# A change to a kernel

A Trainium2 kernel in raw Bass. Each change is traced through the code before it is run; then its result is given, and at the end why.

## The inputs

From the reference program:

~~~python
kernel_name = 'mk_conv_seq_d2_conv_nchw96_r4_490bd8'
~~~

The reference program's inputs, by name, type and shape:

~~~text
x: float32 [4, 24, 64, 64]
L0_conv_rpb_table: float32 [225, 3]
L0_conv_qkv_w: float32 [72, 24]
L0_conv_qkv_b: float32 [72]
L0_conv_proj_w: float32 [24, 24]
L0_conv_proj_b: float32 [24]
L0_conv_norm1_g: float32 [24]
L0_conv_norm1_b: float32 [24]
L0_conv_norm2_g: float32 [24]
L0_conv_norm2_b: float32 [24]
L0_conv_pin_w: float32 [126, 24]
L0_conv_dw_w: float32 [126, 1, 3, 3]
L0_conv_pout_w: float32 [24, 63]
L1_conv_w1: float32 [24, 24]
L1_conv_b1: float32 [24]
L1_conv_g1: float32 [24]
L1_conv_be1: float32 [24]
L1_conv_m1: float32 [24]
L1_conv_v1: float32 [24]
L1_conv_wg: float32 [48, 48]
L1_conv_bg: float32 [48]
L1_conv_gg: float32 [48]
L1_conv_beg: float32 [48]
L1_conv_mg: float32 [48]
L1_conv_vg: float32 [48]
L1_conv_w2: float32 [24, 48]
L1_conv_b2: float32 [24]
L1_conv_g2: float32 [24]
L1_conv_be2: float32 [24]
L1_conv_m2: float32 [24]
L1_conv_v2: float32 [24]
L1_conv_wf1: float32 [96, 24]
L1_conv_bf1: float32 [96]
L1_conv_wf2: float32 [24, 96]
L1_conv_bf2: float32 [24]
~~~

## The kernel

This version passes the check below. Parts that the changes do not touch are left out, as marked.

~~~python
from contextlib import ExitStack
import concourse.bass as bass
from concourse import mybir
F32 = mybir.dt.float32
F32R = mybir.dt.float32r
ALU = mybir.AluOpType
ACT = mybir.ActivationFunctionType
AX = mybir.AxisListType
B, C, H, W = 4, 24, 64, 64
NT = H * W
WS, SHIFT = 8, 4
NH, HD = 3, 8
# ... lines 13 to 15 left out
F4 = 4 * C
CH = 512
NCH = NT // CH
WT = WS * WS
NREG = 4
KX = BC + 1 + NREG
TOK = CH // 128
# ... lines 23 to 44 left out
(X_B1, X_G1, X_BE1, X_M1, X_V1, X_B2, X_G2, X_BE2, X_M2, X_V2, X_BF2, X_BNEPS) = range(12)
PAD = 128
VW = 2 * HD + 2
RING = 4
def build(nc, xw, xt, feat, pack, out):
    scratch = nc.dram_tensor("scratch", [B, PAD + C * NT + PAD], F32, kind="Internal").ap()
    with ExitStack() as ctx:
        def sb(stack, name, shape, dt=F32):
            return stack.enter_context(nc.sbuf_tensor(name, shape, dt))
        def sem(name):
            return ctx.enter_context(nc.semaphore(name))
        psum = ctx.enter_context(nc.psum_tensor("psum", [128, 8 * 512], F32))
        def bank(n, cols=512):
            return psum[:, 512 * n:512 * n + cols]
# ... lines 59 to 80 left out
        def wt(name, c0=0, c1=None):
            r, c = PACK[name]
            a = PACK_AT[name]
            return pk[0:r, a + c0:a + (c if c1 is None else c1)]
        def vec(n):
            return wt("vecs", n, n + 1)
        def vec_x(n):
            return wt("vecs_x", n, n + 1)
        wca, wcb = wt("pina"), wt("pinb")
# ... lines 90 to 95 left out
        xs = sb(att, "xs", [KX, 2, CH])
# ... lines 97 to 101 left out
        gel = sb(late, "gel", [64, 4, CH])
# ... lines 103 to 105 left out
        gf = sb(late, "gf", [F4, 2, B, CH])
# ... lines 107 to 109 left out
        xj = sb(graph, "xj", [128, 4, CH])
        gg = sb(graph, "gg", [128, 2, 2, CH])
        near = sb(graph, "near", [128, 2, 8, W])
        yo = sb(graph, "yo", [128, 2, CH])
# ... lines 114 to 121 left out
        stacked = [sta[:, 1, :], stb[:, 1, :]]
        x_in = [sem(f"x_in{n}") for n in range(RING)]
        channels_in = [sem(f"channels_in{n}") for n in range(RING)]
# ... lines 125 to 131 stand in the diff
        roots_ready, folding, folded = sem("roots_ready"), sem("folding"), sem("folded")
        shift_made, shift_ready = sem("shift_made"), sem("shift_ready")
        sum_ready, mean_ready, cen_ready, sqr_ready, ssq_ready, var_ready, rstd_ready, xhat_ready, xs_turned, \
            xs_ready = (sem(n) for n in ("sum_ready", "mean_ready", "cen_ready", "sqr_ready", "ssq_ready", "var_ready",
                                         "rstd_ready", "xhat_ready", "xs_turned", "xs_ready"))
        x1_turned, sum2_ready, cen2_ready, sqr2_ready, ssq2_ready, var2_ready, rstd2_ready = (
            sem(n) for n in ("x1_turned", "sum2_ready", "cen2_ready", "sqr2_ready", "ssq2_ready", "var2_ready",
                             "rstd2_ready"))
        root_ready = sem("root_ready")
        gained_ready, norm2_ready, y_ready = sem("gained_ready"), sem("norm2_ready"), sem("y_ready")
        y_stored = [sem(f"y_stored{par}") for par in range(2)]
        x1_stored = [sem(f"x1_stored{par}") for par in range(2)]
        q_made, k_made, stq_ready, kmv_ready = (sem(n) for n in ("q_made", "k_made", "stq_ready", "kmv_ready"))
        v_made, val_ready = sem("v_made"), sem("val_ready")
        scores_made, max_ready, diff_ready, turned, probs_ready, mixed = (
            sem(n) for n in ("scores_made", "max_ready", "diff_ready", "turned", "probs_ready", "mixed"))
        rz_ready, ot_ready, out_turned, mt_ready, projected, x1s_ready = (
            sem(n) for n in ("rz_ready", "ot_ready", "out_turned", "mt_ready", "projected", "x1s_ready"))
        bordered, edged = ([sem(f"{name}{n}") for n in range(2)] for name in ("bordered", "edged"))
        pads_in, stack_in = sem("pads_in"), [[sem(f"stack_in{n}{b}") for b in range(B)] for n in range(2)]
        conv_made, gelu_ready, gated_ready = sem("conv_made"), sem("gelu_ready"), sem("gated_ready")
        pout_made, x2_ready, w1_made, h_ready = sem("pout_made"), sem("x2_ready"), sem("w1_made"), sem("h_ready")
        h_doubled = sem("h_doubled")
        gg_ready, gf_ready, x1_zeroed = sem("gg_ready"), sem("gf_ready"), sem("x1_zeroed")
        hpart_ready, hmin_ready = sem("hpart_ready"), sem("hmin_ready")
        rows_ready = sem("rows_ready")
        hcopied, hall_ready = sem("hcopied"), sem("hall_ready")
        near_ready, xj_ready, wg_made = sem("near_ready"), sem("xj_ready"), sem("wg_made")
        w2_made, x3_ready, wf1_made, wf2_made, yo_ready = (
            sem(n) for n in ("w2_made", "x3_ready", "wf1_made", "wf2_made", "yo_ready"))
        xj_in = [[sem(f"xj_in{n}{a}") for a in range(2)] for n in range(4)]
        stored = [sem(f"stored{par}") for par in range(2)]
        last_stored = [sem(f"last_stored{n}") for n in range(2)]
        S1, T1, S2, T2, SG, TG, BF = 0, 1, 2, 3, 4, 5, 6
        R1, RG, R2, ONE, SPARE = 9, 10, 11, 12, 13
        def col(n, rows=128):
            return small[0:rows, n:n + 1]
        def wait(eng, s, count):
            if isinstance(count, int) and count <= 0:
                return
            eng.wait_ge(s, count)
        def chunk(buf, n):
            return buf[:, bass.ts(n, CH)]
        def own_rows(p):
            return slice(64 * p, 64 * p + 64)
        def other_rows(p):
            return slice(64 * (1 - p), 64 * (1 - p) + 64)
        def identity_of(p, par):
            rows = other_rows(p)
            dst = stq[rows, par, p].rearrange("k w (j q) -> k (w j) q", q=WT)
            return dst, wt("eye", rows.start, rows.stop)[rows].unsqueeze(1).to_broadcast([64, 2 * WS, WT])
        def positions_of(p, par):
            rows = other_rows(p)
            dst = kmv[rows, par, p].rearrange("k w h n -> k w (h n)")
            return dst, wt("rpb")[rows].unsqueeze(1).to_broadcast([64, WS, NH * WT])
        def keys_of(p, h, par, at=7, w0=0, w1=WS):
            rows = own_rows(p)
            return (kmv[rows, par, p, w0:w1, h, :],
                    bank(at, WT * (w1 - w0))[rows].rearrange("k (w n) -> k w n", n=WT), wt("scales", h, h + 1)[rows])
        def queries_of(r, par, at=6, w0=0, w1=WS):
            p, j = divmod(r, 2)
            rows = slice(32 * r, 32 * r + 32)
            return (stq[rows, par, p, w0:w1, WT * j:WT * j + WT],
                    bank(at, WT * (w1 - w0))[rows].rearrange("k (w n) -> k w n", n=WT), wt("scales", 3, 4)[rows])
# ... lines 196 to 198 left out
        def y_count(par, b):
            return 16 * (1 if par else 3) * (b + 1)
        def x1_count(par, b):
            return 16 * 5 * (b + 1)
        def store_y(queue, m):
            b, i = divmod(m, 2)
            queue.wait_ge(y_ready, m + 1)
            tokens = scratch[b, PAD:PAD + C * NT].rearrange("(t c) -> t c", c=C)
            def rows_of(row, groups):
                part = tokens[W * row:W * (row + 8 * groups)]
                return part.rearrange("(g p k) c -> p g (k c)", g=groups, k=TOK)
# ... lines 210 to 212 left out
            if i:
                queue.dma_start(rows_of(32 - SHIFT, 4), ytok[:, 1]).then_inc(done, 16)
            else:
                queue.dma_start(rows_of(8 - SHIFT, 3), ytok[:, 0, 1:4]).then_inc(done, 16)
                queue.dma_start(half_of(H - SHIFT), ytok[0:64, 0, 0]).then_inc(done, 16)
                queue.dma_start(half_of(0), ytok[64:128, 0, 0]).then_inc(done, 16)
        def load_stack(queue, b, n):
            c0, c1 = STACKS[n]
            for y in range(3):
                src = scratch[b]
                off = PAD + (y - 1) * W - 1 + c0 * NT
                src = bass.AP(src.tensor, src.offset + off, [[NT, c1 - c0], [1, 3], [1, NT]])
                queue.dma_start(stack(n, b)[y:RS:3], src).then_inc(stack_in[n][b], 16)
# ... lines 226 to 238 stand in the diff
        def conv_bank(u):
            return u % 4 if u < LATE else u % 2
        def bank_free(u):
            return u - 3 if u < LATE else u - 1
# ... lines 243 to 255 stand in the diff
            queue.wait_ge(xj_ready, c + 1)
            for d in range(2):
                own, other = 64 * a + 32 * d, 64 * a + 32 * (1 - d)
                queue.dma_start(chunk(stacked[d], c)[other:other + C], xj[own:own + C, c % 4, :])\
                    .then_inc(xj_in[c % 4][a], 16)
# ... lines 261 to 265 left out
        def _(sp):
            p0, p1, p2, p3 = PACK_LOADS
            def load_tokens(m):
                if m >= RING:
                    sp.wait_ge(cen_ready, m - RING + 1)
                sp.dma_start(xtok[:, m % RING], xt[:, GR * C * m:GR * C * (m + 1)]).then_inc(x_in[m % RING], 16)
            def load_channels(m):
                if m >= RING:
                    sp.wait_ge(x1s_ready, m - RING + 1)
                sp.dma_start(xin[:, m % RING], chunk(xw, m)).then_inc(channels_in[m % RING], 16)
            def store_x1(m):
                b, i = divmod(m, 2)
                sp.wait_ge(x1s_ready, m + 1)
                if m == 0:
                    sp.wait_ge(x1_zeroed, 1)
                pair, j = divmod(b, 2)
                for g in range(4):
                    src = x1s[C * g:C * g + C, i]
                    def half(h):
                        return x1[64 * h + 32 * j:64 * h + 32 * j + C, pair]
                    if g == 0:
                        sp.dma_start(half(1 - i)[:, H // 2 - SHIFT:H // 2], src[:, 0:SHIFT]).then_inc(x1_stored[i], 16)
                        sp.dma_start(half(i)[:, 0:8 - SHIFT], src[:, SHIFT:8]).then_inc(x1_stored[i], 16)
                    else:
                        sp.dma_start(half(i)[:, 8 * g - SHIFT:8 * g + 8 - SHIFT], src).then_inc(x1_stored[i], 16)
            def wait_for_y(b):
                for par in range(2):
                    sp.wait_ge(y_stored[par], y_count(par, b))
            load_tokens(0)
            sp.dma_start(pk[:, p0:p1], pack[:, p0:p1]).then_inc(first_in, 16)
            sp.dma_start(xs[BC:KX, :, :], feat.rearrange("k (i n) -> k i n", i=2)).then_inc(rows_in, 16)
            sp.dma_start(pk[:, p1:p2], pack[:, p1:p2]).then_inc(rpb_in, 16)
            load_tokens(1)
            load_tokens(2)
            sp.dma_start(pk[:, p2:p3], pack[:, p2:p3]).then_inc(weights_in, 16)
# ... lines 301 to 303 left out
            sp.dma_start(bass.AP(scratch.tensor, 0, [[2 * PAD + C * NT, B], [PAD + C * NT, 2], [1, PAD]]),
                         feat[1:2, 0:2 * B * PAD].rearrange("o (b e n) -> (o b) e n", b=B, e=2))\
                .then_inc(pads_in, 16)
            for m in range(NCH):
                if m + RING < NCH:
                    load_tokens(m + RING)
                if m >= 3:
                    store_y(sp, m - 3)
# ... lines 312 to 315 left out
                if m in (4, 6):
                    if m == 4:
                        sp.wait_ge(pads_in, 16)
                    b = m // 2 - 2
                    wait_for_y(b)
                    load_stack(sp, b, 0)
                    load_stack(sp, b, 1)
            store_y(sp, 5)
            wait_for_y(2)
            sp.wait_ge(scores_made, WS * NCH)
            load_stack(sp, 2, 0)
            load_stack(sp, 2, 1)
            store_x1(6)
            store_x1(7)
            wait_for_y(3)
            sp.wait_ge(conv_made, NCH)
            load_stack(sp, 3, 0)
# ... lines 333 to 344 stand in the diff
            g.memset(col(ONE, 128), 1.0).then_inc(one_ready, 1)
            g.memset(stq[:, 0], 0.0).then_inc(queries_zeroed, 1)
            g.memset(val[:], 0.0).then_inc(values_zeroed, 1)
# ... lines 348 to 350 left out
                l = g.memset(blocks[64 * w:64 * w + 64, :, 2 * HD + w:2 * HD + w + 1], 1.0)
            l.then_inc(value_ones, 1)
            pool.wait_ge(first_in, 16)
# ... lines 354 to 361 stand in the diff
            g.memset(power[:], -0.5)
            g.memset(mt[:], 1.0).then_inc(filled, 1)
            def centre(m):
# ... lines 365 to 377 left out
            def second_norm(m):
                b, par = divmod(m, 2)
                pool.wait_ge(cen2_ready, m + 1)
                g.tensor_tensor(gained[:, :, :], cen2[:, par],
                                wt("gain2").unsqueeze(1).to_broadcast([128, GR, C]), ALU.mult)\
# ... lines 383 to 388 left out
                g.tensor_tensor(cen2[:, par], gained[:, :, :],
                                rstd[:, 1, :].unsqueeze(2).to_broadcast([128, GR, C]), ALU.mult).then_inc(norm2_ready, 1)
                pool.wait_ge(norm2_ready, m + 1)
                if b:
                    pool.wait_ge(y_stored[par], y_count(par, b - 1))
                g.tensor_tensor(ytok[:, par].rearrange("p g (k c) -> p k g c", c=C),
                                cen2[:, par].rearrange("p (k g) c -> p k g c", g=4),
                                wt("shift2").unsqueeze(1).unsqueeze(1).to_broadcast([128, TOK, 4, C]), ALU.add)\
                    .then_inc(y_ready, 1)
            def edges(b):
                for n in range(2):
                    image = stack(n, b).rearrange("k (h w) -> k h w", w=W)
                    pool.wait_ge(stack_in[n][b], 48)
                    def mask(part, side):
                        return g.tensor_scalar(part, part, wt("edge", side, side + 1), None, ALU.mult)
# ... lines 404 to 412 left out
            for p in range(2):
                l = g.tensor_copy(*identity_of(p, 1))
# ... lines 415 to 432 left out
            second_norm(7)
            edges(2)
            edges(3)
# ... lines 436 to 443 stand in the diff
                        pool.dma_start(*result_of(c, j, h)).then_inc(stored[c % 2], 16)
        @block.tensor
        def _(pe):
            mm = nc.tensor.matmul
            def first_qk():
                pe.wait_ge(xs_ready, 1)
                pe.wait_ge(rows_in, 16)
                for half in range(2):
                    part = slice(256 * half, 256 * half + 256)
                    mm(bank(FIRST_K[half], 256), wt("wk"), xs[:, 0, part], start=True, stop=True)                        .then_inc(first_k_made, 1)
                    mm(bank(FIRST_Q[half], 256), wt("wq"), xs[:, 0, part], start=True, stop=True)                        .then_inc(first_q_made, 1)
            def make_q(m):
                pe.wait_ge(xs_ready, m + 1)
                mm(bank(6), wt("wq"), xs[:, m % 2, :], start=True, stop=True).then_inc(q_made, 1)
            def make_k(m):
                wait(pe, x1s_ready, m - 2)
                mm(bank(7), wt("wk"), xs[:, m % 2, :], start=True, stop=True).then_inc(k_made, 1)
            def make_v(m, at=6):
                wait(pe, stq_ready, m)
                for t in range(TOK):
                    l = mm(bank(at)[:, BC * t:BC * t + BC], xs[:, m % 2, 128 * t:128 * t + 128], wt("wv"),
                           start=True, stop=True)
                l.then_inc(v_made, 1)
            def turn_xhat(m, at=6):
                pe.wait_ge(xhat_ready, m + 1)
                for k in range(TOK):
                    l = nc.tensor.transpose(bank(at)[0:BC, 128 * k:128 * k + 128], xhat[:, k, :], wt("eye"))
                l.then_inc(xs_turned, 1)
            def turn_x1(m):
                pe.wait_ge(x1s_ready, m + 1)
                at = x1_bank(m)
                rows = x1s[:, m % 2].rearrange("b r w -> b (r w)").rearrange("b (p k) -> b k p", k=TOK)
                for k in range(TOK):
                    l = nc.tensor.transpose(bank(at)[:, BC * k:BC * k + BC], rows[:, k, :],
                                            wt("eye", 0, BC)[0:BC])
                l.then_inc(x1_turned, 1)
            def scores(m, pair):
                t = 4 * m + pair
                if m == 0 and pair % 2 == 0:
                    pe.wait_ge(first_queries, pair // 2 + 1)
                    pe.wait_ge(first_keys, pair // 2 + 1)
                if m and pair == 0:
                    pe.wait_ge(stq_ready, m)
# ... lines 487 to 493 stand in the diff
                    for p in range(2):
                        l = mm(s[:, NH * WT * p:NH * WT * (p + 1)], stq[:, m % 2, p, 2 * pair + w, :],
                               kmv[:, m % 2, p, 2 * pair + w].rearrange("k h n -> k (h n)"), start=True, stop=True)
                    l.then_inc(scores_made, 1)
            def turn(t):
                pe.wait_ge(diff_ready, t + 1)
                wait(pe, probs_ready, t)
                for k in range(2 * NH):
                    l = nc.tensor.transpose(psum[:, 1024 + 128 * k:1024 + 128 * k + 128],
                                            diff[:, t % 2, k].rearrange("p w n -> p (w n)"), wt("eye"))
                l.then_inc(turned, 1)
            def mix(m, l):
                t, half = 4 * m + l, l // 2
                if l == 0:
                    pe.wait_ge(val_ready, m + 1)
                if l % 2 == 0:
                    wait(pe, ot_ready, 2 * m + half - 1)
                if l == 2:
                    wait(pe, cen2_ready, m - 1)
                pe.wait_ge(probs_ready, t + 1)
                o = bank(4 + half)
                for k in range(2 * NH):
                    p, h = divmod(k, NH)
                    at = VW * (6 * (l % 2) + k)
                    for j in range(2):
                        part = slice(128 * k + WT * j, 128 * k + WT * j + WT)
                        x = mm(o[WT * j:WT * j + WT, at:at + VW], pt[:, t % 2, part], val[:, m % 2, l, p, j, h, :],
                               start=True, stop=True)
                x.then_inc(mixed, 1)
            def turn_out(m):
                pe.wait_ge(ot_ready, 2 * m + 2)
                for k in range(TOK):
                    l = nc.tensor.transpose(bank(7)[0:BC, 128 * k:128 * k + 128], ot[:, m % 2, BC * k:BC * k + BC],
                                            wt("eye"))
                l.then_inc(out_turned, 1)
            def project(m):
                pe.wait_ge(mt_ready, m + 1)
                if m == 0:
                    pe.wait_ge(weights_in, 16)
                mm(bank(7)[0:BC], wt("wproj"), mt[:, :], start=True, stop=True).then_inc(projected, 1)
            def attend(m):
# ... lines 535 to 546 stand in the diff
                        make_v(m + 1)
                    if l == 1 and m >= 2 and not last:
                        pe.wait_ge(ot_ready, 2 * m)
                        turn_x1(m - 2)
                    if l == 0 and last:
                        pe.wait_ge(cen2_ready, m - 2)
                        turn_x1(m - 2)
                    if last:
# ... lines 555 to 572 left out
                    mix(m, l)
            pe.wait_ge(first_in, 16)
            turn_xhat(0)
            first_qk()
# ... lines 577 to 586 stand in the diff
            def convolve(u):
                b, c = place_of(u)
                if u % NCH == 0:
                    pe.wait_ge(edged[0], b + 1)
                    pe.wait_ge(edged[1], b + 1)
                wait(pe, gated_ready, bank_free(u))
                mm(bank(conv_bank(u)), wca, chunk(stack(0, b), c), start=True, stop=False)
                mm(bank(conv_bank(u)), wcb, chunk(stack(1, b), c), start=False, stop=True).then_inc(conv_made, 1)
            def gated_out(n):
                pe.wait_ge(gated_ready, gates_before_out(n))
                wait(pe, x2_ready, n)
                for h in range(2):
                    l = mm(bank(out_bank(n))[own_rows(h)], wt("pout"), chunk(gated, 4 * h + n % 4), start=True, stop=True)
# ... lines 600 to 607 stand in the diff
                pe.wait_ge(h_ready, c + 1)
                wait(pe, gg_ready, c)
                for a in range(2):
                    mm(bank(graph_bank(c) + a), wt("wgh")[own_rows(a)], chunk(stacked[0], c)[own_rows(a)], start=True, stop=False)
            def grapher_in_rest(c):
                pe.wait_ge(xj_ready, c + 1)
                for a in range(2):
                    l = mm(bank(graph_bank(c) + a), wt("wgx")[own_rows(a)], xj[own_rows(a), c % 4, :], start=False, stop=True)
                l.then_inc(wg_made, 1)
            def grapher_in(c):
                for a in range(2):
                    pe.wait_ge(xj_in[c % 4][a], 32 * (c // 4 + 1))
                wait(pe, gg_ready, c)
                for d in range(2):
                    for a in range(2):
                        l = mm(bank(graph_bank(c) + a)[own_rows(d)], wt("wg", 64 * d, 64 * d + 64)[own_rows(a)],
                               chunk(stacked[d], c)[own_rows(a)], start=True, stop=True)
                l.then_inc(wg_made, 1)
# ... lines 626 to 632 stand in the diff
                l.then_inc(w2_made, 1)
            def mlp_in(c, slots=range(B)):
                pe.wait_ge(x3_ready, c + 1)
                if c == 0:
                    pe.wait_ge(gg_ready, 4)
                    pe.wait_ge(x3_ready, 4)
                if c == 1:
                    pe.wait_ge(yo_ready, 1)
                wait(pe, gf_ready, 2 * (c - 1) + slots[-1] // 2 + 1)
                for b in slots:
                    rows = slice(32 * b, 32 * b + 32)
                    l = mm(bank(4 + b)[0:F4], wt("wf1")[rows], x_of(c)[rows], start=True, stop=True)
                l.then_inc(wf1_made, 1)
            def mlp_out(c, halves=(0, 1)):
                if c == 0:
                    pe.wait_ge(gf_ready, 2)
# ... lines 649 to 655 stand in the diff
                        l = mm(bank(result_bank(c))[32 * b:32 * b + 32], wt("wf2"), gf[:, c % 2, b, :],
# ... lines 657 to 662 stand in the diff
            convolve(1)
            project(7)
            convolve(2)
            pe.wait_ge(cen2_ready, NCH - 1)
            turn_x1(7)
            for u in range(3, B * NCH):
# ... lines 669 to 671 left out
                if u == 16:
                    mm(bank(7)[0:F4, 0:1], wt("wf1")[0:C], col(T2, C), start=True, stop=True).then_inc(shift_made, 1)
# ... lines 674 to 685 left out
                if u == LATE:
                    mlp_in(0)
                if u == LATE + 2:
                    mlp_out(0)
            gated_out(6)
            mlp_in(1)
# ... lines 692 to 694 left out
            mlp_in(2)
            mlp_out(1)
            grapher_in_first(4)
            mlp_out(2)
            grapher_in_rest(4)
            mlp_in(3)
            for c in range(4, NCH - 1):
                grapher_out(c)
                grapher_in(c + 1)
# ... lines 704 to 714 stand in the diff
            def square(k, m):
                centred, consumed, done = ((cen_ready, ssq_ready, sqr_ready), (cen2_ready, ssq2_ready, sqr2_ready))[k]
                act.wait_ge(centred, m + 1)
                wait(act, consumed, m)
                a(sqr[:, k], (cen2 if k else cen)[:, m % 2], ACT.Square).then_inc(done, 1)
            def take_xs(m, at=6):
                act.wait_ge(xs_turned, m + 1)
                wait(act, v_made, m - 1)
                a(xs[0:BC, m % 2, :], bank(at)[0:BC], ACT.Identity, bias=vec(V_N1B), scale=vec(V_N1G))\
                    .then_inc(xs_ready, 1)
            def take_q(m):
                act.wait_ge(q_made, m)
                wait(act, scores_made, WS * (m - 1))
                if m < 2:
                    act.wait_ge(queries_zeroed, m + 1)
                for r in range(4):
                    dst, src, own = queries_of(r, m % 2)
                    l = a(dst, src, ACT.Copy, scale=own)
                l.then_inc(stq_ready, 1)
            def take_first_q():
                act.wait_ge(queries_zeroed, 1)
                for half in range(2):
                    act.wait_ge(first_q_made, half + 1)
                    for r in range(4):
                        dst, src, own = queries_of(r, 0, FIRST_Q[half], 4 * half, 4 * half + 4)
                        l = a(dst, src, ACT.Copy, scale=own)
                    l.then_inc(first_queries, 1)
            def take_k(m, p):
                act.wait_ge(k_made, m)
                wait(act, scores_made, WS * (m - 1))
                for h in range(NH):
                    dst, src, own = keys_of(p, h, m % 2)
                    l = a(dst, src, ACT.Copy, scale=own)
                if p:
                    l.then_inc(kmv_ready, 1)
            def take_v(m, at=6):
                act.wait_ge(v_made, m + 1)
                wait(act, mixed, 4 * (m - 1))
                if m < 2:
                    act.wait_ge(value_ones, 1)
                for w in range(2):
                    rows = slice(64 * w, 64 * w + 64)
                    dst = val[rows, m % 2].rearrange("k t p j h c -> k (t p j h) c")[:, :, HD * w:HD * w + HD]
                    l = a(dst, bank(at)[rows, 0:TOK * BC].rearrange("k (x d) -> k x d", d=HD), ACT.Copy)
                l.then_inc(val_ready, 1)
            def take_out(m):
                act.wait_ge(out_turned, m + 1)
                wait(act, projected, m)
                if m == 0:
                    act.wait_ge(filled, 1)
                a(mt[0:BC, :], bank(7)[0:BC], ACT.Copy).then_inc(mt_ready, 1)
            def exps(t):
                act.wait_ge(turned, t + 1)
                wait(act, mixed, t - 1)
                a(pt[:, t % 2, :], psum[:, 1024:1024 + 768], ACT.Exp).then_inc(probs_ready, 1)
            def attend(m):
                last = m == NCH - 1
                for l in range(4):
                    if not last or l < 3:
                        exps(4 * m + l + 1)
                    if l == 0 and not last:
                        take_k(m + 1, 0)
                    if l == 1 and not last:
                        take_k(m + 1, 1)
                        take_v(m + 1)
                    if l == (1 if last else 2) and m >= 2:
                        square(1, m - 2)
                    if l == (1 if last else 2) and m >= 1:
# ... lines 783 to 795 left out
            a(col(R1), vec_x(X_V1), ACT.Sqrt, bias=vec_x(X_BNEPS))
            a(col(R2), vec_x(X_V2), ACT.Sqrt, bias=vec_x(X_BNEPS))
            a(col(RG), wt("vecs_g", 4, 5), ACT.Sqrt, bias=vec_x(X_BNEPS)).then_inc(roots_ready, 1)
            a(col(SPARE + 1, 128), col(ONE, 128), ACT.Exp)
# ... lines 800 to 812 stand in the diff
                attend(m)
            def normed(n, part):
                act.wait_ge(w1_made, n + 1)
                a(chunk(stacked[part], n), bank(first_bank(n)), ACT.Identity, bias=col(T1), scale=col(S1))\
                    .then_inc((h_ready, h_doubled)[part], 1)
            def gelu_c(u):
                act.wait_ge(conv_made, u + 1)
                wait(act, gated_ready, u - 3)
                a(gel[:, u % 4, :], bank(conv_bank(u))[0:64], ACT.Gelu).then_inc(gelu_ready, 1)
            def gelu_g(c):
                wait(act, w2_made, c - 1)
# ... lines 824 to 836 stand in the diff
            gelu_c(0)
            take_out(7)
            gelu_c(1)
            for u in range(2, B * NCH):
# ... lines 841 to 847 left out
                if u - 1 in OUT_AT:
                    for part in range(2):
                        normed(OUT_AT[u - 1], part)
                if 0 <= u - GRAPH_AT < 4:
                    gelu_g(u - GRAPH_AT)
                if u in (LATE, LATE + 1):
                    gelu_f(0, u - LATE)
            gelu_f(1, 0)
            gelu_f(1, 1)
            for n in (6, 7):
                for part in range(2):
                    normed(n, part)
            gelu_f(2, 0)
            gelu_f(2, 1)
            gelu_g(4)
            gelu_f(3, 0)
            gelu_f(3, 1)
            for c in range(4, NCH):
# ... lines 866 to 873 stand in the diff
            def add_up(k, m):
                if k == 0:
                    dve.wait_ge(x_in[m % RING], 16 * (m // RING + 1))
                    wait(dve, cen_ready, min(m, 2))
                    wait(dve, mean_ready, m - 2)
                    src, done = xtok[:, m % RING].rearrange("p (g c) -> p g c", c=C), sum_ready
                else:
                    dve.wait_ge(x1_turned, m + 1)
                    wait(dve, cen2_ready, m)
                    src, done = bank(x1_bank(m))[:, 0:TOK * BC].rearrange("p (g c) -> p g c", c=C), sum2_ready
                v.tensor_reduce(sums[:, k, :], src, AX.X, ALU.add).then_inc(done, 1)
                return src
            def centre(k, m):
                src = add_up(k, m)
                summed, done, dst = ((sum_ready, cen_ready, cen), (sum2_ready, cen2_ready, cen2))[k]
                if k:
                    wait(dve, y_ready, m - 1)
                dve.wait_ge(summed, m + 1)
                v.scalar_tensor_tensor(dst[:, m % 2], sums[:, k, :].unsqueeze(2).to_broadcast([128, GR, C]), -1.0 / C,
                                       src, ALU.mult, ALU.add).then_inc(done, 1)
            def variance(k, m):
# ... lines 895 to 897 left out
                v.tensor_reduce(squares[:, k, :], sqr[:, k], AX.X, ALU.add).then_inc(summed, 1)
                dve.wait_ge(summed, m + 1)
                wait(dve, rooted, m)
                v.tensor_scalar(var[:, k, :], squares[:, k, :], 1.0 / C, LN_EPS, ALU.mult, ALU.add).then_inc(done, 1)
# ... lines 902 to 908 left out
            def subtract_max(t):
                slot = t % 2
                wait(dve, turned, t - 1)
                for w in range(2):
                    groups = bank(w, 2 * NH * WT).rearrange("p (g n) -> p g n", n=WT)
                    dve.wait_ge(scores_made, 2 * t + w + 1)
                    v.tensor_reduce(mx[:, slot, w, :], groups, AX.X, ALU.max).then_inc(max_ready, 1)
                    dve.wait_ge(max_ready, 2 * t + w + 1)
                    l = v.tensor_tensor(diff[:, slot, :, w, :], groups,
                                        mx[:, slot, w, :].unsqueeze(2).to_broadcast([128, 2 * NH, WT]), ALU.subtract)
                l.then_inc(diff_ready, 1)
            def divide(m, half):
# ... lines 921 to 923 left out
                v.reciprocal(rz[:, half], o[:, :, 2 * HD:VW]).then_inc(rz_ready, 1)
                dve.wait_ge(rz_ready, g + 1)
                wait(dve, out_turned, m - 1)
                v.tensor_tensor(ot[:, m % 2, 2 * BC * half:2 * BC * (half + 1)]
                                .rearrange("p (n w d) -> p n w d", w=2, d=HD),
                                o[:, :, 0:2 * HD].rearrange("p n (w d) -> p n w d", d=HD),
                                rz[:, half].unsqueeze(3).to_broadcast([128, 12, 2, HD]), ALU.mult).then_inc(ot_ready, 1)
            def residual(m):
                b, par = divmod(m, 2)
                dve.wait_ge(projected, m + 1)
                dve.wait_ge(channels_in[m % RING], 16 * (m // RING + 1))
                if b:
                    dve.wait_ge(x1_stored[par], x1_count(par, b - 1))
                    dve.wait_ge(x1_turned, m - 1)
                src = bank(7)[0:BC].rearrange("p (w r s) -> p w r s", r=WS, s=WS)
                add = xin[:, m % RING].rearrange("p (w r s) -> p w r s", r=WS, s=WS)
# ... lines 940 to 946 left out
            def attend(m):
                last = m == NCH - 1
                def ahead(l):
                    if not last or l < 2:
                        subtract_max(4 * m + l + 2)
# ... lines 952 to 954 left out
                if last:
# ... lines 956 to 959 left out
                if last:
# ... lines 961 to 967 left out
                if last:
# ... lines 969 to 972 left out
                if not last and m >= 1:
                    residual(m - 1)
            def take_first_k(half):
                dve.wait_ge(first_k_made, half + 1)
                for p in range(2):
                    for h in range(NH):
                        dst, src, own = keys_of(p, h, 0, FIRST_K[half], 4 * half, 4 * half + 4)
                        l = v.tensor_scalar(dst, src, own, None, ALU.mult)
                l.then_inc(first_keys, 1)
            centre(0, 0)
# ... lines 983 to 995 stand in the diff
            dve.wait_ge(weights_in, 16)
            dve.wait_ge(roots_ready, 1)
            v.reciprocal(small[:, R1:R2 + 1], small[:, R1:R2 + 1]).then_inc(folding, 1)
            dve.wait_ge(folding, 1)
            norms = ((S1, R1, vec_x(X_G1), vec_x(X_B1), vec_x(X_M1), vec_x(X_BE1), T1),
                     (S2, R2, vec_x(X_G2), vec_x(X_B2), vec_x(X_M2), vec_x(X_BE2), T2),
                     (SG, RG, wt("vecs_g", 1, 2), wt("vecs_g", 0, 1), wt("vecs_g", 3, 4), wt("vecs_g", 2, 3), TG))
# ... lines 1003 to 1007 left out
            for s, r, gain, b0, average, beta, t in norms:
                l = v.scalar_tensor_tensor(col(t), col(t), col(s), beta, ALU.mult, ALU.add)
            v.tensor_tensor(wca, wca, wt("dwa"), ALU.mult)
            v.tensor_tensor(wcb, wcb, wt("dwb"), ALU.mult).then_inc(folded, 1)
            for m in range(1, NCH):
                attend(m)
            def gate(u):
# ... lines 1015 to 1018 left out
                v.tensor_tensor(gated[64 * (b % 2):64 * (b % 2) + 64, c * CH:(c + 1) * CH],
                                bank(conv_bank(u))[64:128], gel[:, u % 4, :], ALU.mult).then_inc(gated_ready, 1)
# ... lines 1021 to 1024 left out
            def parity_minima(n):
                first = n % 4 == 0
                dve.wait_ge(h_ready, n + 1)
                if n == 0:
                    for par in range(2):
                        dve.wait_ge(y_stored[par], y_count(par, B - 1))
                        dve.wait_ge(x1_stored[par], x1_count(par, B - 1))
# ... lines 1032 to 1034 left out
                part = hmin if first else hpart[:, n % 2]
# ... lines 1036 to 1043 left out
            def join_halves(pair):
                wait(dve, near_ready, 8 * pair)
                for h in range(2):
                    l = v.tensor_copy(hall[own_rows(h)], hmin[own_rows(1 - h)])
# ... lines 1048 to 1051 left out
            def nearest(c):
                par = c % 2
                if c == 4:
                    dve.wait_ge(wg_made, 1)
                elif c > 4:
                    for a in range(2):
                        dve.wait_ge(xj_in[c % 4][a], 32)
                if c >= 5:
                    dve.wait_ge(rows_ready, c + 1)
                wait(dve, xj_ready, c - 1)
                for q in range(2):
                    wm = wmin[:, 8 * c:8 * c + 8, :].rearrange("p (r q) x -> p q r x", q=2)[:, q]
                    v.tensor_tensor(near[:, par].rearrange("p (r q) (w x) -> p q r w x", q=2, x=2)[:, q],
                                    hall[:, q, :].rearrange("p (w x) -> p w x", x=2).unsqueeze(1)
                                    .to_broadcast([128, 4, W // 2, 2]),
                                    wm.unsqueeze(2).to_broadcast([128, 4, W // 2, 2]), ALU.min)\
                        .then_inc(near_ready, 1)
                dve.wait_ge(near_ready, 2 * (c + 1))
                v.tensor_tensor(xj[:, c % 4, :], chunk(stacked[0], c), near[:, par].rearrange("p r w -> p (r w)"),
                                ALU.subtract).then_inc(xj_ready, 1)
            def second_residual(n):
                dve.wait_ge(pout_made, n + 1)
                if n % 4 == 0:
                    for par in range(2):
                        dve.wait_ge(x1_stored[par], x1_count(par, 2 * (n // 4) + 1))
                v.tensor_tensor(x_of(n), bank(out_bank(n)), x_of(n), ALU.add).then_inc(x2_ready, 1)
            def add_shortcut(c):
# ... lines 1079 to 1088 stand in the diff
            variance(1, 6)
            gate(0)
            residual(7)
            gate(1)
# ... lines 1093 to 1096 left out
            for u in range(4, B * NCH):
                gate(u)
                if u == 17:
                    dve.wait_ge(shift_made, 1)
                    v.tensor_tensor(col(BF, F4), bank(7)[0:F4, 0:1], wt("bf1"), ALU.add).then_inc(shift_ready, 1)
# ... lines 1102 to 1105 left out
                if u == GRAPH_AT - 3:
                    join_halves(0)
                    nearest(0)
                    nearest(1)
                if u in (GRAPH_AT - 2, GRAPH_AT - 1):
                    nearest(u - GRAPH_AT + 4)
                if 0 <= u - GRAPH_AT - 1 < 4:
                    add_shortcut(u - GRAPH_AT - 1)
                if u == LATE + 3:
                    finish(0)
# ... lines 1116 to 1119 left out
            parity_minima(7)
            join_halves(1)
            nearest(4)
            nearest(5)
# ... lines 1124 to 1139 stand in the diff
    f = np.float32
    def stack_rows():
        return [(slice(3 * z + y, RS, 9), y, z) for y in range(3) for z in range(3)]
    x = np.roll(a["x"], (WS - SHIFT, -SHIFT), axis=(2, 3))
# ... lines 1144 to 1149 left out
    region = np.broadcast_to(2 * below + beyond, (2, 4, 2, WS, WS)).reshape(2 * CH)
    feat = np.zeros((1 + NREG, 2 * CH), f)
# ... lines 1152 to 1156 left out
    for b in range(B):
        rows = slice(C * b, C * b + C)
        p["wq"][rows, 32 * b:32 * b + C] = qkv_w[0:C].T
        p["wk"][rows, 32 * b:32 * b + C] = qkv_w[C:2 * C].T
        p["wv"][rows, rows] = qkv_w[2 * C:].T
        p["wq"][BC, 32 * b:32 * b + C] = qkv_b[0:C]
        p["wk"][BC, 32 * b:32 * b + C] = qkv_b[C:2 * C]
        p["wv"][BC, rows] = qkv_b[2 * C:]
# ... lines 1165 to 1181 left out
        cols = slice(64 * j, 64 * j + G2)
# ... lines 1183 to 1202 left out
    for part in range(2):
# ... lines 1204 to 1209 left out
    for rows, y, z in stack_rows():
# ... lines 1211 to 1225 left out
~~~

## The check

Each version is built for the chip and then run in the instruction-level simulator with its race detector on. The run must end, and the outputs must be finite and agree with the reference within bounds. A version can fail by a data race, a semaphore race, a deadlock, NaN or inf, wrong values, a read of memory that it has not written, or a refusal by the build. The simulator fills memory that was never written with NaN and refuses most reads of bytes that still belong to an earlier tile.

## Change 1, to the kernel above

~~~diff
--- before.py
+++ after.py
@@ -125,7 +125,7 @@
         rows_in, first_in, rpb_in, weights_in = (sem(n) for n in ("rows_in", "first_in", "rpb_in", "weights_in"))
         queries_zeroed, values_zeroed, value_ones, consts_ready, filled = (
             sem(n) for n in ("queries_zeroed", "values_zeroed", "value_ones", "consts_ready", "filled"))
-        rpb_ready = sem("rpb_ready")
+        identities_ready, rpb_ready = sem("identities_ready"), sem("rpb_ready")
         positions_ready, one_ready = sem("positions_ready"), sem("one_ready")
         first_k_made, first_q_made, first_keys, first_queries = (
             sem(n) for n in ("first_k_made", "first_q_made", "first_keys", "first_queries"))
@@ -226,13 +226,14 @@
         out_rows = out.rearrange("b c h w -> (b c) (h w)")
         def x_of(c):
             return x1[:, c // 4, 8 * (c % 4):8 * (c % 4) + 8].rearrange("p r w -> p (r w)")
-        def result_of(c, j, h):
+        def result_of(c, j, h, cols=slice(0, CH)):
             b, n = 2 * (c // 4) + j, 4 * h + c % 4
             rows = 64 * h + 32 * j
-            return out_rows[C * b:C * b + C, n * CH:(n + 1) * CH], yo[rows:rows + C, c % 2, :]
-        def store_last(queue, j, h):
-            queue.wait_ge(yo_ready, NCH + h)
-            queue.dma_start(*result_of(NCH - 1, j, h)).then_inc(last_stored[j], 16)
+            return out_rows[C * b:C * b + C, n * CH + cols.start:n * CH + cols.stop], yo[rows:rows + C, c % 2, cols]
+        LAST = (slice(0, CH // 2), slice(CH // 2, CH))
+        def store_last(queue, j, q):
+            queue.wait_ge(yo_ready, NCH + 1 + q)
+            queue.dma_start(*result_of(NCH - 1, j, 1, LAST[q])).then_inc(last_stored[j], 16)
         OUT_AT = {16 * (n // 4) + 10 + 2 * (n % 4): n for n in range(NCH - 2)}
         GRAPH_AT = 21
         LATE = 26
@@ -243,13 +244,13 @@
         def out_bank(n):
             return 4 if n < 4 else 2 if n < NCH - 1 else 1
         def first_bank(n):
-            return 5 if n < 4 else 3 if n < NCH - 1 else 2
+            return 5 if n < 4 else 2 if n == NCH - 2 else 3
         def graph_bank(c):
             return 6 if c < 4 else 0
         def w2_bank(c):
             return 4 if c < 4 else 2
         def result_bank(c):
-            return (4, 3, 2, 3)[c] if c < 4 else 3
+            return (4, 2, 3, 3)[c] if c < 4 else 3
         def gates_before_out(n):
             return 16 * (n // 4) + 10 + 2 * (n % 4)
         def place_xj(queue, c, a):
@@ -333,12 +334,14 @@
             load_stack(sp, 3, 1)
             for c in (1, 2, 3, 5, 6, 7):
                 place_xj(sp, c, 0)
-            store_last(sp, 0, 0)
-            store_last(sp, 1, 0)
-            store_last(sp, 0, 1)
+            sp.wait_ge(yo_ready, NCH)
+            for j in range(2):
+                sp.dma_start(*result_of(NCH - 1, j, 0)).then_inc(last_stored[j], 16)
+            for q in range(2):
+                store_last(sp, 0, q)
             for par in range(2):
                 sp.wait_ge(stored[par], 16 * B * (NCH // 2 - par))
-                sp.wait_ge(last_stored[par], 32)
+                sp.wait_ge(last_stored[par], 48)
         @block.gpsimd
         def _(pool):
             g = nc.gpsimd
@@ -354,8 +357,12 @@
             pool.wait_ge(queries_zeroed, 1)
             pool.wait_ge(value_ones, 1)
             for p in range(2):
-                g.tensor_copy(*identity_of(p, 0))
+                l = g.tensor_copy(*identity_of(p, 0))
+            l.then_inc(identities_ready, 1)
+            pool.wait_ge(identities_ready, 1)
             pool.wait_ge(rpb_in, 16)
+            g.tensor_copy(*positions_of(0, 0)).then_inc(rpb_ready, 1)
+            pool.wait_ge(rpb_ready, 1)
             g.tensor_copy(*positions_of(1, 0)).then_inc(consts_ready, 1)
             pool.wait_ge(consts_ready, 1)
             g.memset(stq[:, 1], 0.0).then_inc(queries_zeroed, 1)
@@ -436,8 +443,11 @@
             for c in (1, 2, 3):
                 place_xj(pool, c, 1)
             for c in range(NCH - 1):
-                if c in (1, 3, 4):
-                    place_xj(pool, 5 if c == 1 else c + 3, 1)
+                if c == 1:
+                    place_xj(pool, 5, 1)
+                if c == 3:
+                    place_xj(pool, 6, 1)
+                    place_xj(pool, 7, 1)
                 pool.wait_ge(yo_ready, c + 1)
                 for j in range(2):
                     for h in range(2):
@@ -487,7 +497,7 @@
                     pe.wait_ge(kmv_ready, m)
                 if m < 2 and pair == 0:
                     pe.wait_ge(consts_ready, m + 1)
-                    pe.wait_ge((rpb_ready, positions_ready)[m], 1)
+                    wait(pe, positions_ready, m)
                 wait(pe, diff_ready, t)
                 for w in range(2):
                     s = bank(w, 2 * NH * WT)
@@ -535,12 +545,12 @@
                 last = m == NCH - 1
                 for l in range(4):
                     t = 4 * m + l
+                    if not last or l < 3:
+                        turn(t + 1)
                     if l < 2:
                         scores(m, l + 2)
                     elif not last:
                         scores(m + 1, l - 2)
-                    if not last or l < 3:
-                        turn(t + 1)
                     if l == 0 and not last:
                         make_k(m + 1)
                     if l == 1 and not last:
@@ -577,10 +587,10 @@
             make_v(0, 5)
             scores(0, 0)
             pe.wait_ge(first_queries, 2)
+            turn(0)
+            scores(0, 1)
             pe.wait_ge(first_keys, 2)
             turn_xhat(1, 4)
-            turn(0)
-            scores(0, 1)
             make_q(1)
             for m in range(NCH):
                 attend(m)
@@ -600,8 +610,8 @@
                 l.then_inc(pout_made, 1)
             def first_product(n):
                 pe.wait_ge(x2_ready, n + 1)
-                if n < NCH - 1:
-                    wait(pe, h_doubled, n)
+                if n != NCH - 2:
+                    wait(pe, h_doubled, min(n, NCH - 2))
                 mm(bank(first_bank(n)), wt("w1"), x_of(n), start=True, stop=True).then_inc(w1_made, 1)
             def grapher_in_first(c):
                 pe.wait_ge(shift_ready, 1)
@@ -626,7 +636,7 @@
             def grapher_out(c):
                 wait(pe, x3_ready, c)
                 if c == 4:
-                    pe.wait_ge(yo_ready, 3)
+                    pe.wait_ge(yo_ready, 2)
                 pe.wait_ge(gg_ready, c + 1)
                 for a in range(2):
                     l = mm(bank(w2_bank(c))[own_rows(a)], wt("w2"), gg[:, c % 2, a, :], start=True, stop=True)
@@ -649,7 +659,7 @@
                 elif c < 3:
                     pe.wait_ge(h_doubled, NCH - 2 + c)
                 else:
-                    pe.wait_ge(yo_ready, c - 1 if c == 3 else c)
+                    pe.wait_ge(yo_ready, c)
                 for h in halves:
                     pe.wait_ge(gf_ready, 2 * c + h + 1)
                     for b in (2 * h, 2 * h + 1):
@@ -657,6 +667,13 @@
                                start=True, stop=True)
                     if h or c == NCH - 1:
                         l.then_inc(wf2_made, 1)
+            def mlp_last():
+                for q in range(2):
+                    pe.wait_ge(gf_ready, 2 * NCH + q)
+                    for b in (2, 3):
+                        l = mm(bank(result_bank(NCH - 1))[32 * b:32 * b + 32, LAST[q]], wt("wf2"), gf[:, 1, b, LAST[q]],
+                               start=True, stop=True)
+                    l.then_inc(wf2_made, 1)
             pe.wait_ge(folded, 1)
             convolve(0)
             turn_out(7)
@@ -704,11 +721,12 @@
                 mlp_out(c - 1)
                 mlp_in(c)
             grapher_out(7)
+            mlp_in(7, range(2))
             mlp_out(6, (0,))
-            mlp_in(7, range(2))
             mlp_in(7, range(2, B))
             mlp_out(6, (1,))
-            mlp_out(7)
+            mlp_out(7, (0,))
+            mlp_last()
         @block.scalar
         def _(act):
             a = nc.scalar.activation
@@ -800,13 +818,12 @@
             take_xs(0)
             square(0, 1)
             take_first_q()
+            take_v(0, 5)
             act.wait_ge(rpb_in, 16)
-            for p in range(2):
-                l = a(*positions_of(p, 1), ACT.Copy)
-            l.then_inc(positions_ready, 1)
-            take_v(0, 5)
+            a(*positions_of(0, 1), ACT.Copy)
+            exps(0)
             take_xs(1, 4)
-            exps(0)
+            a(*positions_of(1, 1), ACT.Copy).then_inc(positions_ready, 1)
             take_q(1)
             square(0, 2)
             for m in range(NCH):
@@ -824,13 +841,13 @@
                 act.wait_ge(wg_made, c + 1)
                 a(gg[:, c % 2], psum[:, 512 * graph_bank(c):512 * graph_bank(c) + 1024].rearrange("p (a n) -> p a n", a=2),
                   ACT.Gelu, bias=col(TG), scale=col(SG)).then_inc(gg_ready, 1)
-            def gelu_f(c, half):
+            def gelu_f(c, half, cols=slice(0, CH)):
                 if c == 0 and half == 0:
                     act.wait_ge(shift_ready, 1)
                 act.wait_ge(wf1_made, c + 1 + (half if c == NCH - 1 else 0))
                 wait(act, wf2_made, c - 1)
-                a(gf[:, c % 2, 2 * half:2 * half + 2, :],
-                  psum[0:F4, 2048 + 1024 * half:2048 + 1024 * half + 1024].rearrange("p (b n) -> p b n", b=2),
+                a(gf[:, c % 2, 2 * half:2 * half + 2, cols],
+                  psum[0:F4, 2048 + 1024 * half:2048 + 1024 * half + 1024].rearrange("p (b n) -> p b n", b=2)[:, :, cols],
                   ACT.Gelu, bias=col(BF, F4)).then_inc(gf_ready, 1)
             act.wait_ge(folded, 1)
             square(1, 6)
@@ -866,8 +883,13 @@
                 if c + 1 < NCH:
                     gelu_g(c + 1)
                 gelu_f(c, 0)
-                gelu_f(c, 1)
-            store_last(act, 1, 1)
+                if c + 1 < NCH:
+                    gelu_f(c, 1)
+                else:
+                    for q in range(2):
+                        gelu_f(c, 1, LAST[q])
+            for q in range(2):
+                store_last(act, 1, q)
         @block.vector
         def _(dve):
             v = nc.vector
@@ -983,13 +1005,11 @@
             variance(0, 0)
             first_normalise()
             centre(0, 1)
-            dve.wait_ge(rpb_in, 16)
-            v.tensor_copy(*positions_of(0, 0)).then_inc(rpb_ready, 1)
             dve.wait_ge(first_in, 16)
             take_first_k(0)
             variance(0, 1)
+            subtract_max(0)
             take_first_k(1)
-            subtract_max(0)
             add_up(0, 2)
             subtract_max(1)
             attend(0)
@@ -1079,10 +1099,10 @@
                 dve.wait_ge(w2_made, c + 1)
                 dve.wait_ge(w1_made, c + 1)
                 v.scalar_tensor_tensor(x_of(c), bank(w2_bank(c)), col(S2), x_of(c), ALU.mult, ALU.add).then_inc(x3_ready, 1)
-            def finish(c, rows=slice(0, 128), part=0):
+            def finish(c, rows=slice(0, 128), cols=slice(0, CH), part=0):
                 dve.wait_ge(wf2_made, c + 1 + part)
                 wait(dve, stored[c % 2], 16 * B * (c // 2))
-                v.tensor_scalar(yo[rows, c % 2, :], bank(result_bank(c))[rows], vec_x(X_BF2)[rows], None, ALU.add)\
+                v.tensor_scalar(yo[rows, c % 2, cols], bank(result_bank(c))[rows, cols], vec_x(X_BF2)[rows], None, ALU.add)\
                     .then_inc(yo_ready, 1)
             centre(1, 6)
             divide(7, 1)
@@ -1124,16 +1144,17 @@
             finish(1)
             finish(2)
             row_minima(6)
+            nearest(6)
             add_shortcut(4)
-            nearest(6)
-            finish(3)
             row_minima(7)
             nearest(7)
+            finish(3)
             for c in range(5, NCH):
                 add_shortcut(c)
                 finish(c - 1)
-            for h in range(2):
-                finish(7, own_rows(h), h)
+            finish(7, own_rows(0))
+            for q in range(2):
+                finish(7, own_rows(1), LAST[q], 1 + q)
     return nc
 def lay_out(a):
     import numpy as np
~~~

### Trace

1. Hunks in order.
- New semaphore identities_ready; rpb_ready stays.
- result_of takes cols; LAST halves a chunk; store_last(queue, j, q) stores quarters of yo.
- first_bank: n=6→2, n=7→3. result_bank: c=1→2, c=2→3.
- SP tail: whole h=0 stores, then q stores, last_stored wait 48.
- Pool: identities wait, positions_of(0,0) moved in; place_xj(6,1) and (7,1) at c==3.
- scores: positions_ready only at m=1. PE attend: turn before scores. PE prologue reordered.
- first_product, grapher_out, mlp_out waits; new mlp_last; tail order.
- ACT prologue order; gelu_f with cols; ACT q stores.
- DVE: position copy gone, subtract_max(0) earlier, tail order, finish with cols.

2. Positions, par 0. positions_of(0,0) writes kmv rows 64:128, p=0; positions_of(1,0) writes rows 0:64, p=1. Pool waits identities_ready 1, rpb_in 16, rpb_ready 1, and the last copy raises consts_ready to 1. scores(0,0) has `pe.wait_ge(consts_ready, m + 1)`, so both copies and both identities are covered. take_first_k writes own rows, which are disjoint. The source and destination are SBUF, legal for GpSimd. This closes.

3. Positions, par 1. ACT issues positions_of(0,1) without an increment and positions_of(1,1) with one. ACT is a strict FIFO engine, and `wait(pe, positions_ready, m)` waits 1 at m=1, none at m=0. Good.

4. PE prologue. scores(0,1) uses windows 2 and 3, which belong to half 0 of keys and queries, so first_keys 1 is enough. turn(0) writes banks 2 and 3 after first_queries 2 but before first_keys 2. Whether FIRST_K[1] lies in bank 2 or 3 is in a left out line; the retained wait stands directly before turn_xhat(1,4), which fits bank 4, but it is not shown.

5. ACT prologue. exps(0) now precedes take_xs(1,4), so probs_ready 1 no longer shows that bank 4 was read. mix(0,0) writes bank 4. PE issues make_q(1) before attend(0), and it has `pe.wait_ge(xs_ready, m + 1)`, that is 2, raised by take_xs(1,4). Bank 4 is free. Bank 5: mix waits val_ready 1, after take_v(0,5). For deadlock: exps(0) needs turned 1, which needs diff_ready 1 (subtract_max(0), after scores(0,0)) and first_queries 2, earlier on ACT. DVE reaches take_first_k(1) after subtract_max(0) and needs only first_k_made 2. No cycle.

6. attend. At t, turn(t+1) waits diff_ready t+2 and probs_ready t+1; scores(t+2) waits diff_ready t+2 as before. The only added dependence is scores(t+2) on exps(t), which needs mixed t-1. At t=0: exps(0) precedes. At t=14 (m=3, l=2): exps(14) needs mix 0..12, issued. At the last, m=7, l=1: turn(30), scores(7,3), exps(29) needs 28 mixes, issued. ACT work left out between exps could matter, but the printed take_k and take_v wait on earlier PE work.

7. Bank renaming. first_product(6) writes bank 2, also out_bank(6); x2_ready 7 closes the residual read. first_product(7) writes bank 3 after h_doubled 6, so normed(5) is done. mlp_out(1) writes bank 2 after h_doubled 7 (normed(6)). mlp_out(2) writes bank 3 after h_doubled 8 (normed(7)). mlp_out(3), bank 3, waits yo_ready 3, finish(2). grapher_out(4), bank 2, waits yo_ready 2, finish(1). All readers are covered.

8. DVE and Pool tail. nearest(6) needs xj_in[2] 32 and nearest(7) xj_in[3] 32, from place_xj 2 and 3, which are early. Pool at c==2 waits yo_ready 3, and finish(2) precedes nearest(6). At c==3 it waits xj_ready 8, and nearest(7) sits before finish(3). add_shortcut(4) needs grapher_out(4), which needs only yo_ready 2. mlp_out(3) needs yo_ready 3, then finish(3). mlp_out(4) needs yo_ready 4. No cycle appears.

9. Last counts. wf1_made: 7 after c=6, then 8 and 9. gf_ready: 14 after gelu_f(6,1), 15, then 16 and 17 for the quarters. mlp_in(7, range(2)) waits 13, the rest 14. wf2_made: 7, 8 after mlp_out(7,(0,)), then 9 and 10. finish waits 8, 9, 10; yo_ready becomes 8, 9, 10; stores wait 8, 9, 10. last_stored[0]: 16+32=48, and last_stored[1]: 16 from SP plus 32 from ACT=48. The counts agree.

10. Is bank 3 safe while it is written in quarters? mlp_last q=0 writes bank 3, partitions 64:128, columns 0:256, and raises wf2_made to 9. DVE then runs `finish(7, own_rows(1), LAST[q], 1 + q)` with q=0: `dve.wait_ge(wf2_made, c + 1 + part)` is 9, and it reads bank 3, partitions 64:128. PE's q=1 waits only `pe.wait_ge(gf_ready, 2 * NCH + q)`, 17 from ACT, then writes bank 3, partitions 64:128, columns 256:512. yo_ready 9 is waited on only by the stores, so nothing orders the DVE read against this PE write.

11. Are disjoint columns enough? The Trainium skill's PSUM page says that a TensorE write and a VectorE read in one bank and 32-partition quadrant collide whether the bytes are the same or not, and asks for guarding by bank × quadrant. The finish of rows 0:64 beside writes to 64:128 is in other quadrants and is safe. The q=0 read beside the q=1 write shares quadrants 2 and 3. The timing makes it real: gelu q=1 covers 512 elements per partition, about 0.43 µs, while two 256-column matmuls and then a DVE read of 256 columns span a similar time, so they can overlap.

12. Does `start=True` of q=1 harm q=0's data? It clears bits only, and q=0 has no later accumulation, so the values stay. The fault is the conflict alone.

13. Weighing: semaphore counts, bank handovers and slot reuse close. The unseen FIRST_K banks remain a small risk. The ranking finding is the unordered pair on bank 3, at the very end of the run: PE q=1 write against DVE q=0 read. The forecast is a data race of the bank-conflict kind; the doubt is whether the detector counts disjoint columns of one bank.

Verdict before the run: it fails with a data race (chance of passing: 38 in 100).

### Result

The version failed with a data race.

~~~text
PsumBankConflict: PSUM bank conflict (core 0): DVE READ(psum) and the earlier PE WRITE(psum) both use PSUM bank 3, partitions 64-95, and nothing orders them: the earlier instruction is PE instruction #1060 and engine DVE is only synchronized with PE instructions through #1059.
Prior Instruction I-1956 :  PE Matmult wait:S[gf_ready]>=17 out=[dt.float32@psum_set+263936:[[4096, 32], [1, 256]]] in=[dt.float32@gf_set+3328:[[4096, 96], [1, 256]], dt.float32@pk_set+2092:[[2124, 96], [1, 32]]] start_tensor_calc=True stop_tensor_calc=True tile_size=(128, 32) tile_position=(0, 64) 
Current Instruction I-3378 : DVE TensorScalarPtr wait:S[stored1]>=192 out=[dt.float32@yo_set+66048:[[1024, 64], [1, 256]]] in=[dt.float32@psum_set+263680:[[4096, 64], [1, 256]], dt.float32@pk_set+136437:[[2124, 64], [1, 1]]] op0=AluOpType.add reverse0=False op1=AluOpType.bypass reverse1=False apply_transpose=False is_tensor_scalar_addr=False is_scalar_tensor_tensor=False is_tensor_tensor_scan=False negate_second_output=False  update:S[yo_ready]++1
~~~

## Trying a fix

Steps 10 and 11 found this: PE #1060 is the `gf_ready` >= 17 write of columns 256:512, and the DVE read I-3378 of columns 0:256 is synchronized only through #1059. The last quarter needs its own bank; bank 2 is free after `x3_ready` 8 and keeps the quarters overlapped.

~~~diff
--- before.py
+++ after.py
@@ -250,6 +250,6 @@
         def w2_bank(c):
             return 4 if c < 4 else 2
-        def result_bank(c):
-            return (4, 2, 3, 3)[c] if c < 4 else 3
+        def result_bank(c, part=0):
+            return (4, 2, 3, 3)[c] if c < 4 else 2 if part == 2 else 3
         def gates_before_out(n):
             return 16 * (n // 4) + 10 + 2 * (n % 4)
@@ -672,5 +672,5 @@
                     pe.wait_ge(gf_ready, 2 * NCH + q)
                     for b in (2, 3):
-                        l = mm(bank(result_bank(NCH - 1))[32 * b:32 * b + 32, LAST[q]], wt("wf2"), gf[:, 1, b, LAST[q]],
+                        l = mm(bank(result_bank(NCH - 1, 1 + q))[32 * b:32 * b + 32, LAST[q]], wt("wf2"), gf[:, 1, b, LAST[q]],
                                start=True, stop=True)
                     l.then_inc(wf2_made, 1)
@@ -1103,5 +1103,5 @@
                 dve.wait_ge(wf2_made, c + 1 + part)
                 wait(dve, stored[c % 2], 16 * B * (c // 2))
-                v.tensor_scalar(yo[rows, c % 2, cols], bank(result_bank(c))[rows, cols], vec_x(X_BF2)[rows], None, ALU.add)\
+                v.tensor_scalar(yo[rows, c % 2, cols], bank(result_bank(c, part))[rows, cols], vec_x(X_BF2)[rows], None, ALU.add)\
                     .then_inc(yo_ready, 1)
             centre(1, 6)
~~~

The last quarter is written to and read from bank 2, while the first stays in bank 3. `add_shortcut(7)` is the last earlier reader of bank 2, and `mlp_in(7)` waits for its `x3_ready` 8 before `mlp_last`. `finish` waits `wf2_made` 10 for that quarter. No semaphore count changes. The remaining risk is a fault that the first message hid in the few instructions or stores at the end of the run, or a wrong value. Chance of passing: 88 in 100.

The patched version passed the check.

The run confirms that with the last quarter in bank 2 the check finds no conflict and the values agree; the patched version was not run on a chip. The patch cures the fault, adds no wait and keeps the quarters of the change. It gives up only a second bank for the last product. The other place to mend is `mlp_last`, with a wait for `yo_ready` 9 before q=1, which would end the overlap.

## Why change 1 failed

The deciding rule is to guard PSUM by bank and quadrant rather than by address; it is in the Trainium skill's PSUM page. In the passing kernel, `mlp_out(7)` wrote each row half once, so the early `finish` read rows 0:64 while PE wrote 64:128, which are other quadrants. By that page a chip would be harmed whenever the two accesses overlap: status 1004 and mostly wrong read data. No chip run is shown.

The trace in hindsight. Steps 10 and 11 decided it, and both hold. The counts of step 9 recompute as given. Step 4 rested on left-out lines for `FIRST_K`, and step 6 left unseen ACT work open; the patched version keeps both parts, so the check accepts them. The doubt in step 13, whether disjoint columns of one bank count, is settled by the message: they do. The overlap time in step 11 is an estimate that no run timed.

To carry over. When a PSUM result is split by columns so that one half is read while the next is computed, check that the halves lie in different banks or quadrants, or that a wait orders the read against the next matmul.
